# A change to a kernel

A Trainium2 kernel in raw Bass. Each change is traced through the code before it is run; then its result is given, and at the end why.

## The kernel

This version passes the check below. Parts that the changes do not touch are left out, as marked.

~~~python
from contextlib import ExitStack
import numpy as np
import concourse.bass as bass
from concourse import mybir
F32 = mybir.dt.float32
F32R = mybir.dt.float32r
BF16 = mybir.dt.bfloat16
I32 = mybir.dt.int32
U32 = mybir.dt.uint32
ALU = mybir.AluOpType
ACT = mybir.ActivationFunctionType
AX_X = mybir.AxisListType.X
P = 128
EPS = 1e-5
FLOOR = 0.25
ds = bass.ds
def product(pe, out, l_hi, l_lo, r_hi, r_lo, first=True, last=True):
    pe.matmul(out, l_hi, r_hi, start=first, stop=False)
    pe.matmul(out, l_hi, r_lo, start=False, stop=False)
    return pe.matmul(out, l_lo, r_hi, start=False, stop=last)
# ... lines 21 to 23 left out
def attention_phase(nc, d, x, cT_in, wmod, wqkv, wo, mask):
    NB, S, H = x.shape
    D = P
    HC = H // P
    NT = S // P
    NBLK = S // 512
    GQ = 256
# ... lines 31 to 34 left out
    with ExitStack() as ctx:
        sb = lambda n, s, t: ctx.enter_context(nc.sbuf_tensor(n, s, t))
        sem = lambda n: ctx.enter_context(nc.semaphore(n))
        bank = [ctx.enter_context(nc.psum_tensor(f"a_bank{i}", [P, 512], F32)) for i in range(8)]
        s_bank, t_bank, o_bank = bank[0:4], bank[4:6], bank[6:8]
        rows, ident = d.mod_rows, d.ident
        X = sb("X", [P, 2, NT, H], F32)
# ... lines 42 to 53 left out
        mv = sb("mv", [P, NT, 2], F32)
        veps = sb("veps", [P, NT], F32)
        rstd = sb("rstd", [P, NT], F32)
# ... lines 57 to 68 left out
        flat = prob[:, :, :].rearrange("p a s -> p (a s)")
        wmod_sb = flat[:, 0:HC * 6 * H].rearrange("p (k n) -> p k n", k=HC)
        w_raw = flat[:, HC * 6 * H:HC * (6 * H + 3 * D)].rearrange("p (k n) -> p k n", k=HC)
# ... lines 72 to 84 left out
        x_loaded = sem("x_loaded")
# ... lines 86 to 88 left out
        w_split = sem("w_split")
# ... lines 90 to 94 left out
        mv_done = sem("mv_done")
        veps_done = sem("veps_done")
        rstd_done = sem("rstd_done")
# ... lines 98 to 379 left out
            def aggregate(n):
                hold(dve, d, stats_done, NT * n + NT)
                for t in range(NT):
                    dve.bn_aggr(mv[:, t, :], stats[:, t, :]).then_inc(mv_done, 1)
            def normalise(n, buffer):
                dve.wait_ge(rstd_done, n + 1)
                for t in range(NT):
                    dve.tensor_scalar(xhat[:, t, :], X[:, buffer, t, :], mv[:, t, 0:1], rstd[:, t:t + 1],
                                      ALU.subtract, ALU.mult).then_inc(xhat_done, 1)
# ... lines 389 to 502 left out
def inside(n, count):
    return not isinstance(n, int) or 0 <= n < count
def split_weights(eng, raw, hi, lo, done, n):
# ... lines 506 to 512 stand in the diff
    sem = lambda n: ctx.enter_context(nc.semaphore(f"{tag}_{n}"))
# ... lines 514 to 520 stand in the diff
    f.xT_mm, f.xT_hi_done, f.xT_lo_done = sem("xT_mm"), sem("xT_hi_done"), sem("xT_lo_done")
    f.gate_mm, f.up_mm, f.silu_done, f.prod_done = sem("gate_mm"), sem("up_mm"), sem("silu_done"), sem("prod_done")
    f.aT_mm, f.aT_hi_done, f.aT_lo_done = sem("aT_mm"), sem("aT_hi_done"), sem("aT_lo_done")
    f.y_mm, f.y_out, f.rows_ready = sem("y_mm"), sem("y_out"), sem("rows_ready")
    flat = lambda t, par: t[:, par, :, :].rearrange("p c t -> p (c t)")
    def pe_turn_rows(pe, m, par, rows):
# ... lines 527 to 533 stand in the diff
        pe.wait_ge(f.prod_done, m + 1)
        if inside(m - 1, count):
            pe.wait_ge(f.aT_lo_done, m)
# ... lines 537 to 549 stand in the diff
            pe.wait_ge(f.y_out, m - 1)
        hi, lo = weights[2]
        for c in range(IC):
            mm = product(pe, f.y_bank[par][:, 0:H], aT_hi[:, par, c, :], aT_lo[:, par, c, :], hi(c), lo(c),
                         c == 0, c == IC - 1)
# ... lines 555 to 561 stand in the diff
    def act_silu(act, m, par):
        act.wait_ge(f.gate_mm, m + 1)
# ... lines 564 to 570 stand in the diff
        dve.tensor_tensor(flat(aT_lo, par), a_bank[:, 0:I], flat(aT_hi, par).bitcast(F32),
                          ALU.subtract).then_inc(f.aT_lo_done, 1)
    def dve_products(dve, m, par):
        dve.wait_ge(f.silu_done, m + 1)
        dve.wait_ge(f.up_mm, m + 1)
        dve.tensor_tensor(prod[:, par, :], silu_g[:, par, :], u_bank[:, 0:I], ALU.mult).then_inc(f.prod_done, 1)
    f.pe_turn_rows, f.pe_turn_products, f.pe_gate_up, f.pe_down = pe_turn_rows, pe_turn_products, pe_gate_up, pe_down
    f.act_rows_high, f.act_products_high, f.act_silu = act_rows_high, act_products_high, act_silu
# ... lines 579 to 591 stand in the diff
    HC, IC = H // P, I // P
    E = d.E
# ... lines 594 to 605 stand in the diff
        su_hi, su_lo = sb("su_hi", [P, HC, I], F32R), sb("su_lo", [P, HC, I], F32R)
        sd_hi, sd_lo = sb("sd_hi", [P, IC, H], F32R), sb("sd_lo", [P, IC, H], F32R)
# ... lines 608 to 637 stand in the diff
        route, rank_mm, placed = sem("route"), sem("rank_mm"), sem("placed")
        sent = [sem(f"sent{g}") for g in range(len(d.groups) - 1)]
        z_v = x1.rearrange("(b t p) h -> b p t h", p=P, t=TB)
        block = ctx.enter_context(nc.Block())
# ... lines 642 to 647 stand in the diff
            peeled = 4 if g == 0 else 2
            for n in range(first, first + peeled):
# ... lines 650 to 785 stand in the diff
                                  ALU.mult).then_inc(f.y_out, 1)
            def shared_out(m, par):
# ... lines 788 to 877 stand in the diff
    IC = I // P
    NBLK = d.blocks
    W = HC * I
    with ExitStack() as ctx:
        sb = lambda n, s, t: ctx.enter_context(nc.sbuf_tensor(n, s, t))
        sem = lambda n: ctx.enter_context(nc.semaphore(n))
        f = gated_blocks(ctx, nc, d, "e", NBLK, H, I)
        w_raw = sb("e_w_raw", [P, 3 * W], F32)
# ... lines 886 to 890 left out
        count = sb("count", [P, E], F32)
# ... lines 892 to 897 left out
        shift = sb("shift", [P, E + 1], F32)
# ... lines 899 to 908 left out
        w_loaded, w_split = sem("e_w_loaded"), sem("e_w_split")
        zeroed, padded, moving = sem("zeroed"), sem("padded"), sem("moving")
        plan, last_sent = sem("plan"), sem("last_sent")
# ... lines 912 to 917 left out
        half = lambda m, par: m // 2 if isinstance(m, int) else (m - par) // 2
        def steps(eng, step):
# ... lines 920 to 931 left out
        def _(sp):
            for m, src in enumerate((gate_w, up_w, down_w)):
                sp.dma_start(w_raw[:, W * m:W * m + W], src[0].rearrange("p a b -> p (a b)")).then_inc(first_loaded, 16)
            sp.wait_ge(zeroed, 2)
            sp.dma_start(d.x_rows[d.spare_row:d.spare_row + P * E, :].rearrange("(e p) h -> p e h", p=P),
                         zeros[:].unsqueeze(1).to_broadcast([P, E, H])).then_inc(padded, 16)
            sp.wait_ge(free_known, 1)
            for e in range(E):
                row = sp.value_load(free_i[0:1, e:e + 1], min_val=0, max_val=d.all_rows - P)
# ... lines 941 to 947 stand in the diff
            def store(m, par):
                sp.wait_ge(f.y_out, m + 1)
                rows = slice(P * m, P * m + P) if isinstance(m, int) else ds(P * m, P)
                sp.dma_start(d.y_rows[rows, :], y[:, par, :]).then_inc(y_stored[par], 16)
            def step(n, par):
                if inside(n + 2, NBLK):
                    hold(sp, d, f.xT_mm, n + 1)
                    load(n + 2, par)
                if inside(n - 2, NBLK):
                    store(n - 2, par)
# ... lines 958 to 1001 left out
            def step(n, par):
                if inside(n - 2, NBLK):
                    output(n - 2, par)
                if inside(n - 1, NBLK):
                    f.act_products_high(act, n - 1, 1 - par)
                if inside(n + 1, NBLK):
                    f.act_rows_high(act, n + 1, 1 - par)
                f.act_silu(act, n, par)
# ... lines 1010 to 1023 left out
            def step(n, par):
                if par == 0:
                    who[:] = experts(n // 2 if isinstance(n, int) else half(n, 0))
                e = who[2 + par]
                if inside(n - 2, NBLK):
                    f.pe_down(pe, n - 2, par, weights(who[par]))
                if inside(n - 1, NBLK):
                    f.pe_turn_products(pe, n - 1, 1 - par)
                if inside(n + 1, NBLK):
                    turn_rows(n + 1, 1 - par)
                pe.wait_ge(w_split, 2 * e + 2)
                f.pe_gate_up(pe, n, par, weights(e))
# ... lines 1036 to 1047 left out
        def _(dve):
            p = [0]
            def op(ins):
                ins.then_inc(plan, 1)
                p[0] += 1
                dve.wait_ge(plan, p[0])
# ... lines 1054 to 1089 left out
            def step(n, par):
                if inside(n - 1, NBLK):
                    f.dve_products_low(dve, n - 1, 1 - par)
                if inside(n + 1, NBLK):
                    f.dve_rows_low(dve, n + 1, 1 - par)
                f.dve_products(dve, n, par)
# ... lines 1096 to 1098 left out
def last_phase(nc, d, shared_gate, shared_up, shared_down, out):
    H = out.shape[3]
    I = shared_gate.shape[2]
    HC, IC = H // P, I // P
    NT, TB = d.NT, d.NT // d.NB
    EARLY = TB * d.early
    LATE = NT - EARLY
    DEPTH = 4
    with ExitStack() as ctx:
        sb = lambda n, s, t: ctx.enter_context(nc.sbuf_tensor(n, s, t))
        sem = lambda n: ctx.enter_context(nc.semaphore(n))
# ... lines 1110 to 1112 left out
        g_raw, g_hi, g_lo = (matrix("l_g_" + n, HC, I, t) for n, t in (("raw", F32), ("hi", F32R), ("lo", F32R)))
        u_raw, u_hi, u_lo = (matrix("l_u_" + n, HC, I, t) for n, t in (("raw", F32), ("hi", F32R), ("lo", F32R)))
        w_raw, w_hi, w_lo = (matrix("l_d_" + n, IC, H, t) for n, t in (("raw", F32), ("hi", F32R), ("lo", F32R)))
        y1, y2 = sb("y1", [P, 2, DEPTH, H], F32), sb("y2", [P, 2, DEPTH, H], F32)
        first = sb("first", [P, 2, 2, H], F32)
# ... lines 1118 to 1130 stand in the diff
        stored = sem("stored")
        weights = ((g_raw, g_hi, g_lo), (u_raw, u_hi, u_lo), (w_raw, w_hi, w_lo))
        block = ctx.enter_context(nc.Block())
        def tile(g, i):
            return EARLY * g + i
# ... lines 1136 to 1150 left out
        def _(sp):
            for n, src in enumerate((shared_gate, shared_up, shared_down)):
                sp.dma_start(weights[n][0][:], src).then_inc(w_loaded[n], 16)
            for i in range(LATE // 4):
                for g in range(2):
                    n = tile(g, 4 * i)
                    sp.wait_ge(out_done[g], 4 * i + 4)
                    sp.dma_start(out[n // TB, :, n % TB:n % TB + 4, :], d.Z[:, n:n + 4, :]).then_inc(stored, 16)
            sp.wait_ge(stored, 16 * (NT // 4))
        @block.scalar
        def _(act):
            def normalise(i):
                if i >= 2:
# ... lines 1164 to 1170 stand in the diff
                    act.wait_ge(both_done[g], i - 1)
# ... lines 1172 to 1178 stand in the diff
                act.wait_ge(w_loaded[n], 16)
                act.activation(hi[:], raw[:], ACT.Copy).then_inc(w_high, 1)
            f.act_rows_high(act, 0, 0)
            for i in range(LATE):
# ... lines 1183 to 1196 left out
        def _(pe):
            columns = [(lambda c: g_hi[:, c, :], lambda c: g_lo[:, c, :]),
                       (lambda c: u_hi[:, c, :], lambda c: u_lo[:, c, :]),
                       (lambda c: w_hi[:, c, :], lambda c: w_lo[:, c, :])]
            def step(i, par):
                if inside(i - 2, LATE):
                    f.pe_down(pe, i - 2, par, columns)
                if inside(i - 1, LATE):
                    f.pe_turn_products(pe, i - 1, 1 - par)
                if inside(i + 1, LATE):
                    f.pe_turn_rows(pe, i + 1, 1 - par, h[:, 1 - par, :])
                f.pe_gate_up(pe, i, par, columns)
# ... lines 1209 to 1221 left out
        def _(dve):
            def scale(i):
                row = d.mod_rows[:, tile(1, i) // TB, 2 * H:3 * H]
                dve.wait_ge(norm_done, i + 1)
                dve.tensor_tensor(scaled[:, i % 2, :], norm[:, i % 2, :], row, ALU.mult).then_inc(scaled_done, 1)
            def shift(i):
                row = d.mod_rows[:, tile(1, i) // TB, H:2 * H]
                dve.wait_ge(scaled_done, i + 1)
                if i >= 2:
                    dve.wait_ge(f.xT_mm, i - 1)
                dve.tensor_tensor(h[:, i % 2, :], scaled[:, i % 2, :], row, ALU.add).then_inc(f.rows_ready, 1)
# ... lines 1233 to 1238 left out
            def add_shared(i):
                dve.wait_ge(both_done[1], i + 1)
                dve.wait_ge(f.y_mm, i + 1)
                dve.tensor_tensor(with_shared[:, i % 2, :], f.y_bank[i % 2][:, 0:H], both[:, 1, i % 2, :],
                                  ALU.add).then_inc(f.y_out, 1)
            def gate(g, i):
# ... lines 1245 to 1248 left out
                src = with_shared[:, i % 2, :] if g else both[:, 0, i % 2, :]
                dve.tensor_tensor(gated[:, g, i % 2, :], src, gate_row(tile(g, i)), ALU.mult).then_inc(gated_done[g], 1)
            def output(g, i):
# ... lines 1252 to 1259 stand in the diff
            for n, (raw, hi, lo) in enumerate(weights):
                dve.wait_ge(w_high, n + 1)
                dve.tensor_tensor(lo[:], raw[:], hi[:].bitcast(F32), ALU.subtract).then_inc(w_split, 1)
            f.dve_rows_low(dve, 0, 0)
            for i in range(LATE):
# ... lines 1265 to 1304 left out
    d.before = sb("before", [P, P], BF16)
    d.ones = sb("ones", [P, P], BF16)
    d.codes = sb("codes", [P, E], F32)
# ... lines 1308 to 1332 left out
def layer(nc, x, mask, cT_in, wmod, wqkv, wo, shared_gate, shared_up, shared_down, router_w, router_bias,
          gate_w, up_w, down_w, out):
    d = Namespace()
    NB, S, H = x.shape
    E = router_w.shape[2]
    T = NB * S
    TOP = 2
    d.NB, d.NT, d.E = NB, T // P, E
# ... lines 1341 to 1345 left out
    d.x1 = nc.dram_tensor("x1", (T, H), F32, kind="Internal").ap()
    d.x_rows = nc.dram_tensor("x_rows", (d.all_rows, H), F32, kind="Internal").ap()
    d.y_rows = nc.dram_tensor("y_rows", (d.blocks * P, H), F32, kind="Internal").ap()
    with ExitStack() as ctx:
        sb = lambda n, s, t: ctx.enter_context(nc.sbuf_tensor(n, s, t))
        sem = lambda n: ctx.enter_context(nc.semaphore(n))
# ... lines 1352 to 1360 stand in the diff
        d.score = sb("score", [P, TOP, T // P], F32)
        d.s_gate = sem("s_gate")
# ... lines 1363 to 1365 left out
        constants(nc, d, sb, sem, E, d.blocks)
        attention_phase(nc, d, x, cT_in, wmod, wqkv, wo, mask)
# ... lines 1368 to 1374 stand in the diff
def kernel(**inputs):
    from concourse import bacc
# ... lines 1377 to 1379 left out
    H = a["wmod"].shape[0]
    E, _, I = a["ffn_gate_w"].shape
# ... lines 1382 to 1408 left out
~~~

## The check

Each version is built for the chip and then run in the instruction-level simulator with its race detector on. The run must end, and the outputs must be finite and agree with the reference within bounds. A version can fail by a data race, a semaphore race, a deadlock, NaN or inf, wrong values, a read of memory that it has not written, or a refusal by the build. The simulator fills memory that was never written with NaN and refuses most reads of bytes that still belong to an earlier tile. The race detector takes semaphore waits and drains, with what follows from them, as order. Queue order serves between TensorE's matmuls and transposes, except in the row-tile case below; on another engine it does not order a compute instruction's write after an earlier compute instruction's read, whatever the distance. It also counts as data races, when nothing orders them, two engines on one PSUM bank and 32-partition quadrant, reads included; two matmuls from different row tiles of one tiling mode into one bank and quadrant; and two Pool instructions in which different Q7 cores both read or both write the same 16 partitions, the cores being counted from each operand's start partition. A wait on an engine's compute instruction covers its earlier compute instructions. Most reads of SBUF or PSUM bytes last written under another tensor's name are refused, padding included.

## Change 1, to the kernel above

~~~diff
--- before.py
+++ after.py
@@ -506,7 +506,7 @@
     eng.tensor_copy(hi, raw).then_inc(done, 1)
     eng.wait_ge(done, n + 1)
     eng.tensor_tensor(lo, raw, hi.bitcast(F32), ALU.subtract).then_inc(done, 1)
-def gated_blocks(ctx, nc, d, tag, count, H, I):
+def gated_blocks(ctx, nc, d, tag, count, H, I, streams=1):
     HC, IC = H // P, I // P
     f = Namespace()
     sb = lambda n, s, t: ctx.enter_context(nc.sbuf_tensor(f"{tag}_{n}", s, t))
@@ -514,7 +514,7 @@
     f.bank = [ctx.enter_context(nc.psum_tensor(f"{tag}_bank{i}", [P, 512], F32)) for i in range(8)]
     g_bank, u_bank, a_bank, x_bank = f.bank[0:4]
     f.y_bank = f.bank[4:6]
-    xT_hi, xT_lo = sb("xT_hi", [P, 2, HC, P], F32R), sb("xT_lo", [P, 2, HC, P], F32R)
+    xT_hi, xT_lo = sb("xT_hi", [P, 2, streams * HC, P], F32R), sb("xT_lo", [P, 2, streams * HC, P], F32R)
     f.xT_hi, f.xT_lo = xT_hi, xT_lo
     silu_g, prod = sb("silu_g", [P, 2, I], F32), sb("prod", [P, 2, I], F32)
     aT_hi, aT_lo = sb("aT_hi", [P, 2, IC, P], F32R), sb("aT_lo", [P, 2, IC, P], F32R)
@@ -527,7 +527,7 @@
         pe.wait_ge(f.rows_ready, f.ready_at(m))
         if inside(m - 1, count):
             pe.wait_ge(f.xT_lo_done, m)
-        for c in range(HC):
+        for c in range(streams * HC):
             mm = pe.transpose(x_bank[:, P * c:P * c + P], rows[:, P * c:P * c + P], d.ident[:])
         mm.then_inc(f.xT_mm, 1)
     def pe_turn_products(pe, m, par):
@@ -537,13 +537,18 @@
         for c in range(IC):
             mm = pe.transpose(a_bank[:, P * c:P * c + P], prod[:, par, P * c:P * c + P], d.ident[:])
         mm.then_inc(f.aT_mm, 1)
-    def pe_gate_up(pe, m, par, weights):
+    def pe_gate_up(pe, m, par, weights, beside=iter(())):
         pe.wait_ge(f.xT_lo_done, m + 1)
         for out, hi, lo, done in ((g_bank, *weights[0], f.gate_mm), (u_bank, *weights[1], f.up_mm)):
             for c in range(HC):
-                mm = product(pe, out[:, 0:I], xT_hi[:, par, c, :], xT_lo[:, par, c, :], hi(c), lo(c),
-                             c == 0, c == HC - 1)
-            mm.then_inc(done, 1)
+                x_hi, x_lo = xT_hi[:, par, c, :], xT_lo[:, par, c, :]
+                for k, (l, w) in enumerate(((x_hi, hi(c)), (x_hi, lo(c)), (x_lo, hi(c)))):
+                    mm = pe.matmul(out[:, 0:I], l, w, start=(c == 0 and k == 0), stop=(c == HC - 1 and k == 2))
+                    if c == HC - 1 and k == 2:
+                        mm.then_inc(done, 1)
+                    small = next(beside, None)
+                    if small:
+                        small()
     def pe_down(pe, m, par, weights):
         pe.wait_ge(f.aT_lo_done, m + 1)
         if inside(m - 2, count):
@@ -555,7 +560,7 @@
         mm.then_inc(f.y_mm, 1)
     def act_rows_high(act, m, par):
         act.wait_ge(f.xT_mm, m + 1)
-        act.activation(flat(xT_hi, par), x_bank[:, 0:H], ACT.Copy).then_inc(f.xT_hi_done, 1)
+        act.activation(flat(xT_hi, par), x_bank[:, 0:streams * H], ACT.Copy).then_inc(f.xT_hi_done, 1)
     def act_products_high(act, m, par):
         act.wait_ge(f.aT_mm, m + 1)
         act.activation(flat(aT_hi, par), a_bank[:, 0:I], ACT.Copy).then_inc(f.aT_hi_done, 1)
@@ -564,7 +569,7 @@
         act.activation(silu_g[:, par, :], g_bank[:, 0:I], ACT.Silu).then_inc(f.silu_done, 1)
     def dve_rows_low(dve, m, par):
         dve.wait_ge(f.xT_hi_done, m + 1)
-        dve.tensor_tensor(flat(xT_lo, par), x_bank[:, 0:H], flat(xT_hi, par).bitcast(F32),
+        dve.tensor_tensor(flat(xT_lo, par), x_bank[:, 0:streams * H], flat(xT_hi, par).bitcast(F32),
                           ALU.subtract).then_inc(f.xT_lo_done, 1)
     def dve_products_low(dve, m, par):
         dve.wait_ge(f.aT_hi_done, m + 1)
@@ -579,13 +584,15 @@
     f.dve_rows_low, f.dve_products_low, f.dve_products = dve_rows_low, dve_products_low, dve_products
     return f
 def dispatch(pool, d, h_rows, g, sent):
-    TB = h_rows.shape[1]
     first, size = d.groups[g]
-    for n in range(first, first + size):
-        for k in range(2):
-            pool.indirect_dma_start(
-                d.x_rows, bass.IndirectOffsetOnAxis(ap=d.place_i[:, k, n:n + 1], axis=0),
-                h_rows[:, n % TB, :], None).then_inc(sent, 16)
+    CHUNK = h_rows.shape[2]
+    for i in range(first, first + size):
+        for half in range(2):
+            n = d.steps * half + i
+            for k in range(2):
+                pool.indirect_dma_start(
+                    d.x_rows, bass.IndirectOffsetOnAxis(ap=d.place_i[:, k, n:n + 1], axis=0),
+                    h_rows[:, half, i % CHUNK, :], None).then_inc(sent, 16)
 def shared_phase(nc, d, x1, shared_gate, shared_up, shared_down, router_w, router_bias):
     N, H = x1.shape
     I = shared_gate.shape[2]
@@ -594,12 +601,13 @@
     NB = d.NB
     NT = N // P
     TB = NT // NB
-    EARLY = TB * d.early
+    STEPS = d.steps
+    CHUNK = TB // 2
     Z, rows = d.Z, d.mod_rows
     with ExitStack() as ctx:
         sb = lambda n, s, t: ctx.enter_context(nc.sbuf_tensor(n, s, t))
         sem = lambda n: ctx.enter_context(nc.semaphore(n))
-        f = gated_blocks(ctx, nc, d, "s", NT, H, I)
+        f = gated_blocks(ctx, nc, d, "s", STEPS, H, I, streams=2)
         f.ready_at = lambda m: m + 1
         l_bank, r_bank = f.bank[6], f.bank[7]
         sg_hi, sg_lo = sb("sg_hi", [P, HC, I], F32R), sb("sg_lo", [P, HC, I], F32R)
@@ -608,30 +616,32 @@
         rw_raw = sb("rw_raw", [P, HC, E], F32)
         rw_hi, rw_lo = sb("rw_hi", [P, HC, E], F32R), sb("rw_lo", [P, HC, E], F32R)
         bias = sb("bias", [P, E], F32)
-        h_rows = [sb("h_rows", [P, TB, H], F32), d.last_rows]
-        w_raw = d.last_rows[:, :, :].rearrange("p t h -> p (t h)")
+        h_rows = [sb("h_rows", [P, 2, CHUNK, H], F32), d.last_rows]
+        w_raw = d.last_rows[:, :, :, :].rearrange("p s t h -> p (s t h)")
         raw = lambda o, a, b: w_raw[:, o:o + a * b].rearrange("p (a b) -> p a b", a=a)
         sg_raw, su_raw, sd_raw = raw(0, HC, I), raw(HC * I, HC, I), raw(2 * HC * I, IC, H)
-        h = sb("h", [P, 2, H], F32)
-        norm = sb("norm", [P, 2, H], F32)
-        scaled = sb("scaled", [P, 2, H], F32)
+        h = sb("h", [P, 2, 2, H], F32)
+        norm = sb("norm", [P, 2, 2, H], F32)
+        scaled = sb("scaled", [P, 2, 2, H], F32)
         gy = sb("gy", [P, 2, H], F32)
-        mv, rstd = d.mv, d.rstd
+        mv, rstd, offset = d.mv, d.rstd, d.offset
         veps = sb("s_veps", [P, NT], F32)
-        three = lambda n, t=F32: sb(n, [P, TB, E], t)
+        three = lambda n, t=F32: sb(n, [P, CHUNK, 2, E], t)
         logits, probs = three("logits"), three("probs")
         same, coded, pick1, rest, pick2, chosen = (three(n) for n in ("same", "coded", "pick1", "rest", "pick2", "chosen"))
         chosen_bf = three("chosen_bf", BF16)
         slot = three("slot")
-        best1, code1, best2, code2 = (sb(n, [P, TB], F32) for n in ("best1", "code1", "best2", "code2"))
-        total = sb("total", [P, TB], F32)
+        best1, code1, best2, code2 = (sb(n, [P, CHUNK, 2], F32) for n in ("best1", "code1", "best2", "code2"))
+        total = sb("total", [P, CHUNK, 2], F32)
         base = d.base
         w_loaded = [sem(f"s_w_loaded{i}") for i in range(5)]
-        x_loaded = sem("s_x_loaded")
+        x_loaded = [sem(f"s_x_loaded{b}") for b in range(NB)]
+        x_first = sem("s_x_first")
         w_high, w_split = sem("s_w_high"), sem("s_w_split")
         weights = ((rw_raw[:], rw_hi, rw_lo), (sg_raw, sg_hi, sg_lo), (su_raw, su_hi, su_lo), (sd_raw, sd_hi, sd_lo))
         WEIGHT_DMA = (0, 2, 3, 4)
         mv_done, veps_done, rstd_done = sem("s_mv_done"), sem("s_veps_done"), sem("s_rstd_done")
+        offset_done = sem("s_offset_done")
         norm_done, scaled_done, copied = sem("norm_done"), sem("scaled_done"), sem("copied")
         gy_done = sem("gy_done")
         logit_mm, logit_done, prob_done = sem("logit_mm"), sem("logit_done"), sem("prob_done")
@@ -642,6 +652,8 @@
         CHOSEN = 13
         SCORED = CHOSEN + 4
         ROUTE = SCORED + 6
+        FEW = 4
+        ORDER = [b + NB // 2 * half for b in range(NB // 2) for half in range(2)]
         def pairs(eng, g, step, behind_first=None):
             first, size = d.groups[g]
             b = first // TB
@@ -650,136 +662,181 @@
                 step(n, n % 2, b)
                 if n == first and g and behind_first:
                     behind_first(g - 1)
-            with eng.Fori(peeled // 2, size // 2 - 1) as i:
-                step(2 * i + first, 0, b)
-                step(2 * i + (first + 1), 1, b)
+            if size > peeled + 2:
+                with eng.Fori(peeled // 2, size // 2 - 1) as i:
+                    step(2 * i + first, 0, b)
+                    step(2 * i + (first + 1), 1, b)
             step(first + size - 2, 0, b)
             step(first + size - 1, 1, b)
-        def shared(n, b):
-            return 0 <= n < EARLY if isinstance(n, int) else b < d.early
         def tile(n):
             return n if isinstance(n, int) else ds(n, 1)
         def span(n):
             return slice(n, n + 1) if isinstance(n, int) else ds(n, 1)
         def batch(n, b):
             return n // TB if isinstance(n, int) else b
+        def both_halves(b, o):
+            return rows[:, b:b + NB // 2 + 1:NB // 2, o:o + H]
         @block.sync
         def _(sp):
+            for half in range(2):
+                b = NB // 2 * half
+                sp.dma_start(Z[:, TB * b:TB * b + FEW, :], z_v[b, :, 0:FEW, :]).then_inc(x_first, 16)
             for n, (dst, src) in enumerate(((rw_raw[:], router_w), (bias[:], router_bias.to_broadcast([P, E])),
                                             (sg_raw, shared_gate), (su_raw, shared_up), (sd_raw, shared_down))):
                 sp.dma_start(dst, src).then_inc(w_loaded[n], 16)
-            for b in range(NB):
-                sp.dma_start(Z[:, TB * b:TB * b + TB, :], z_v[b]).then_inc(x_loaded, 16)
-                sp.wait_ge(x_loaded, 16 * (b + 1))
+            for b in ORDER:
+                o = FEW if b % (NB // 2) == 0 else 0
+                sp.dma_start(Z[:, TB * b + o:TB * b + TB, :], z_v[b, :, o:TB, :]).then_inc(x_loaded[b], 16)
+            for b in ORDER:
+                sp.wait_ge(x_loaded[b], 16)
         @block.gpsimd
         def _(pool):
-            for b in range(NB):
+            for n, b in enumerate(ORDER):
                 tb = slice(TB * b, TB * b + TB)
-                pool.wait_ge(mv_done, TB * (b + 1))
+                pool.wait_ge(mv_done, TB * (n + 1))
                 pool.tensor_scalar(veps[:, tb], mv[:, tb, 1], EPS, None, ALU.add).then_inc(veps_done, 1)
-                pool.wait_ge(veps_done, b + 1)
+                pool.wait_ge(veps_done, n + 1)
                 pool.tensor_tensor(rstd[:, tb], veps[:, tb], d.minus_half[:], ALU.pow).then_inc(rstd_done, 1)
             for g, (first, size) in enumerate(d.groups[:-1]):
                 pool.wait_ge(placed, 2 * g + 2)
                 pool.wait_ge(copied, first + size)
-                dispatch(pool, d, h_rows[first // TB % 2], g, sent[g])
+                dispatch(pool, d, h_rows[first // CHUNK % 2], g, sent[g])
             for g, (first, size) in enumerate(d.groups[:-1]):
-                pool.wait_ge(sent[g], 32 * size)
+                pool.wait_ge(sent[g], 64 * size)
         @block.scalar
         def _(act):
+            def normalise(m, par, b):
+                if isinstance(m, int) and m == 0:
+                    act.wait_ge(x_first, 32)
+                if isinstance(m, int) and m == FEW:
+                    for k in (b, b + NB // 2):
+                        act.wait_ge(x_loaded[k], 16)
+                if isinstance(m, int) and m % TB == 0:
+                    act.wait_ge(offset_done, 2 * b + 2)
+                    if m:
+                        for k in (b, b + NB // 2):
+                            act.wait_ge(x_loaded[k], 16)
+                for half in range(2):
+                    n = m + STEPS * half
+                    if inside(m - 2, STEPS) and not half:
+                        act.wait_ge(scaled_done, m - 1)
+                    if isinstance(m, int):
+                        src, scale, shift = Z[:, n, :], rstd[:, n:n + 1], offset[:, n:n + 1]
+                    else:
+                        src, scale, shift = Z[:, ds(n, 1), :], rstd[:, ds(n, 1)], offset[:, ds(n, 1)]
+                    act.activation(norm[:, par, half, :], src, ACT.Identity, scale=scale, bias=shift
+                                   ).then_inc(norm_done, 1)
             def copy_rows(m, par, b):
                 act.wait_ge(f.rows_ready, m + 1)
-                if isinstance(m, int) and m == TB:
-                    act.wait_ge(w_split, 4)
-                if isinstance(m, int) and m % TB == 0 and b >= 2:
-                    for g, (first, size) in enumerate(d.groups):
-                        if first // TB == b - 2:
-                            act.wait_ge(sent[g], 32 * size)
-                act.activation(h_rows[b % 2][:, tile(m - TB * b), :], h[:, par, :], ACT.Copy).then_inc(copied, 1)
+                if isinstance(m, int):
+                    chunk, place = m // CHUNK, m % CHUNK
+                    if m == CHUNK:
+                        act.wait_ge(w_split, 4)
+                    if place == 0 and chunk >= 2:
+                        for g, (first, size) in enumerate(d.groups):
+                            if first // CHUNK == chunk - 2:
+                                act.wait_ge(sent[g], 64 * size)
+                else:
+                    chunk = now[0]
+                    place = m - CHUNK * chunk
+                act.activation(h_rows[chunk % 2][:, :, tile(place), :], h[:, par, :, :], ACT.Copy).then_inc(copied, 1)
             def step(n, par, b):
-                if shared(n - 1, b):
+                if inside(n - 1, STEPS):
                     f.act_products_high(act, n - 1, 1 - par)
-                if inside(n + 1, NT):
+                if inside(n + 1, STEPS):
                     f.act_rows_high(act, n + 1, 1 - par)
-                if shared(n, b):
-                    f.act_silu(act, n, par)
-                if inside(n + 2, NT):
+                if inside(n + 3, STEPS):
+                    normalise(n + 3, 1 - par, batch(n + 3, b))
+                f.act_silu(act, n, par)
+                if inside(n + 2, STEPS):
                     copy_rows(n + 2, par, batch(n + 2, b))
+            now = [0]
+            normalise(0, 0, 0)
             for n, (raw_w, hi, lo) in enumerate(weights):
                 act.wait_ge(w_loaded[WEIGHT_DMA[n]], 16)
                 act.activation(hi[:], raw_w, ACT.Copy).then_inc(w_high, 1)
+            normalise(1, 1, 0)
             copy_rows(0, 0, 0)
+            f.act_rows_high(act, 0, 0)
+            normalise(2, 0, 0)
             copy_rows(1, 1, 0)
-            f.act_rows_high(act, 0, 0)
             for g, (first, size) in enumerate(d.groups):
+                now[0] = first // CHUNK
                 pairs(act, g, step)
                 act.wait_ge(logit_done, first + size)
-                act.activation(probs[:, first % TB:first % TB + size], logits[:, first % TB:first % TB + size],
-                               ACT.Sigmoid).then_inc(prob_done, 1)
+                own = slice(first % CHUNK, first % CHUNK + size)
+                act.activation(probs[:, own], logits[:, own], ACT.Sigmoid).then_inc(prob_done, 1)
+            f.act_products_high(act, STEPS - 1, 1)
         @block.tensor
         def _(pe):
             columns = [(lambda c: sg_hi[:, c, :], lambda c: sg_lo[:, c, :]),
                        (lambda c: su_hi[:, c, :], lambda c: su_lo[:, c, :]),
                        (lambda c: sd_hi[:, c, :], lambda c: sd_lo[:, c, :])]
             def router(n, par):
-                if inside(n - 1, NT):
+                def small(half, c, k):
+                    x = (f.xT_lo if k == 2 else f.xT_hi)[:, par, HC * half + c, :]
+                    w = (rw_lo if k == 1 else rw_hi)[:, c, :]
+                    mm = pe.matmul(l_bank[:, E * half:E * half + E], x, w, start=(c == 0 and k == 0),
+                                   stop=(c == HC - 1 and k == 2))
+                    if half == 1 and c == HC - 1 and k == 2:
+                        mm.then_inc(logit_mm, 1)
+                return iter([lambda half=half, c=c, k=k: small(half, c, k)
+                             for half in range(2) for c in range(HC) for k in range(3)])
+            def step(n, par, b):
+                if inside(n - 2, STEPS):
+                    f.pe_down(pe, n - 2, par, columns)
+                if inside(n - 1, STEPS):
+                    f.pe_turn_products(pe, n - 1, 1 - par)
+                if inside(n + 1, STEPS):
+                    f.pe_turn_rows(pe, n + 1, 1 - par, flat(h, 1 - par))
+                if inside(n - 1, STEPS):
                     pe.wait_ge(logit_done, n)
-                pe.wait_ge(f.xT_lo_done, n + 1)
-                for c in range(HC):
-                    mm = product(pe, l_bank[:, 0:E], f.xT_hi[:, par, c, :], f.xT_lo[:, par, c, :],
-                                 rw_hi[:, c, :], rw_lo[:, c, :], c == 0, c == HC - 1)
-                mm.then_inc(logit_mm, 1)
-            def step(n, par, b):
-                if shared(n - 2, b):
-                    f.pe_down(pe, n - 2, par, columns)
-                if shared(n - 1, b):
-                    f.pe_turn_products(pe, n - 1, 1 - par)
-                if inside(n + 1, NT):
-                    f.pe_turn_rows(pe, n + 1, 1 - par, h[:, 1 - par, :])
-                if shared(n, b):
-                    f.pe_gate_up(pe, n, par, columns)
-                router(n, par)
+                f.pe_gate_up(pe, n, par, columns, router(n, par))
+            flat = lambda t, par: t[:, par, :, :].rearrange("p s h -> p (s h)")
             def ranks(g):
                 first, size = d.groups[g]
                 pe.wait_ge(route, ROUTE * g + CHOSEN)
-                flat = chosen_bf[:, first % TB:first % TB + size, :].rearrange("p t e -> p (t e)")
-                W = size * E
-                pe.matmul(r_bank[:, 0:W], d.before[:], flat, start=True, stop=False)
-                for s in range(1, size):
-                    pe.matmul(r_bank[:, E * s:W], d.ones[:], flat[:, 0:W - E * s], start=False, stop=s == size - 1)
-                for t in range(size):
-                    mm = pe.matmul(r_bank[:, W:W + E], d.ones[:], flat[:, E * t:E * t + E],
-                                   start=(t == 0), stop=(t == size - 1))
+                picks = chosen_bf[:, first % CHUNK:first % CHUNK + size].rearrange("p t s e -> p (t s e)")
+                W = 2 * size * E
+                pe.matmul(r_bank[:, 0:W], d.before[:], picks, start=True, stop=False)
+                for s in range(1, 2 * size):
+                    pe.matmul(r_bank[:, E * s:W], d.ones[:], picks[:, 0:W - E * s], start=False,
+                              stop=s == 2 * size - 1)
+                for t in range(2 * size):
+                    mm = pe.matmul(r_bank[:, W:W + E], d.ones[:], picks[:, E * t:E * t + E],
+                                   start=(t == 0), stop=(t == 2 * size - 1))
                 mm.then_inc(rank_mm, 1)
-            f.pe_turn_rows(pe, 0, 0, h[:, 0, :])
+            f.pe_turn_rows(pe, 0, 0, flat(h, 0))
             pe.wait_ge(w_split, 4)
             for g in range(len(d.groups)):
                 pairs(pe, g, step, ranks)
             ranks(len(d.groups) - 1)
+            f.pe_down(pe, STEPS - 2, 0, columns)
+            f.pe_turn_products(pe, STEPS - 1, 1)
+            f.pe_down(pe, STEPS - 1, 1, columns)
         @block.vector
         def _(dve):
-            def normalise(m, par, b):
-                if isinstance(m, int) and m % TB == 0:
-                    dve.wait_ge(rstd_done, b + 1)
-                    dve.wait_ge(x_loaded, 16 * (b + 1))
-                dve.tensor_scalar(norm[:, par, :], Z[:, tile(m), :], mv[:, tile(m), 0:1], rstd[:, span(m)],
-                                  ALU.subtract, ALU.mult).then_inc(norm_done, 1)
-                dve.wait_ge(norm_done, m + 1)
-                dve.tensor_tensor(scaled[:, par, :], norm[:, par, :], rows[:, b, 2 * H:3 * H],
+            def scale(m, par, b):
+                dve.wait_ge(norm_done, 2 * m + 2)
+                dve.tensor_tensor(scaled[:, par, :, :], norm[:, par, :, :], both_halves(b, 2 * H),
                                   ALU.mult).then_inc(scaled_done, 1)
             def shift(m, par, b):
                 dve.wait_ge(scaled_done, m + 1)
-                if inside(m - 2, NT):
+                if inside(m - 2, STEPS):
                     dve.wait_ge(f.xT_mm, m - 1)
                     dve.wait_ge(copied, m - 1)
-                dve.tensor_tensor(h[:, par, :], scaled[:, par, :], rows[:, b, H:2 * H],
+                dve.tensor_tensor(h[:, par, :, :], scaled[:, par, :, :], both_halves(b, H),
                                   ALU.add).then_inc(f.rows_ready, 1)
-            def add_logits(n, b):
+            def add_logits(n):
                 if isinstance(n, int) and n == 0:
                     dve.wait_ge(w_loaded[1], 16)
                 dve.wait_ge(logit_mm, n + 1)
-                dve.tensor_tensor(logits[:, tile(n - TB * b), :], l_bank[:, 0:E], bias[:],
-                                  ALU.add).then_inc(logit_done, 1)
+                place = n % CHUNK if isinstance(n, int) else ds(n - CHUNK * now[0], 1)
+                out = logits[:, place].rearrange("p s e -> p (s e)") if isinstance(n, int) else \
+                    logits[:, place].rearrange("p o s e -> p (o s e)")
+                dve.tensor_tensor(out.rearrange("p (s e) -> p s e", s=2),
+                                  l_bank[:, 0:2 * E].rearrange("p (s e) -> p s e", s=2),
+                                  bias[:].unsqueeze(1).to_broadcast([P, 2, E]), ALU.add).then_inc(logit_done, 1)
             def gated(m, par, b):
                 dve.wait_ge(f.y_mm, m + 1)
                 dve.tensor_tensor(gy[:, par, :], f.y_bank[par][:, 0:H], rows[:, b, 3 * H:4 * H],
@@ -788,90 +845,108 @@
                 dve.wait_ge(f.y_out, m + 1)
                 dve.tensor_tensor(Z[:, tile(m), :], gy[:, par, :], Z[:, tile(m), :], ALU.add).then_inc(gy_done, 1)
             def step(n, par, b):
-                if inside(n + 2, NT):
-                    normalise(n + 2, par, batch(n + 2, b))
-                if shared(n - 2, b):
+                if inside(n + 2, STEPS):
+                    scale(n + 2, par, batch(n + 2, b))
+                if inside(n - 2, STEPS):
                     gated(n - 2, par, batch(n - 2, b))
-                if inside(n + 2, NT):
+                if inside(n + 2, STEPS):
                     shift(n + 2, par, batch(n + 2, b))
-                if shared(n - 2, b):
+                if inside(n - 2, STEPS):
                     shared_out(n - 2, par)
-                if shared(n - 1, b):
+                if inside(n - 1, STEPS):
                     f.dve_products_low(dve, n - 1, 1 - par)
-                if inside(n + 1, NT):
+                if inside(n + 1, STEPS):
                     f.dve_rows_low(dve, n + 1, 1 - par)
-                if shared(n, b):
-                    f.dve_products(dve, n, par)
-                add_logits(n, b)
+                f.dve_products(dve, n, par)
+                add_logits(n)
+            def halves(t, first, size):
+                return t.rearrange("p (s t) -> p t s", s=2)[:, first:first + size]
             def choose(g):
                 first, size = d.groups[g]
-                own = slice(first % TB, first % TB + size)
+                own = slice(first % CHUNK, first % CHUNK + size)
                 r = [ROUTE * g]
                 def op(ins):
                     ins.then_inc(route, 1)
                     r[0] += 1
                     dve.wait_ge(route, r[0])
-                wide = lambda v: v[:, own].unsqueeze(2).to_broadcast([P, size, E])
-                codes = d.codes[:].unsqueeze(1).to_broadcast([P, size, E])
+                three_d = lambda v: v[:, own].rearrange("p t s e -> p (t s) e")
+                two_d = lambda v: v[:, own].rearrange("p t s -> p (t s)")
+                wide = lambda v: two_d(v).unsqueeze(2).to_broadcast([P, 2 * size, E])
+                codes = d.codes[:].unsqueeze(1).to_broadcast([P, 2 * size, E])
                 dve.wait_ge(prob_done, g + 1)
-                op(dve.tensor_reduce(best1[:, own], probs[:, own], AX_X, ALU.max))
-                op(dve.tensor_tensor(same[:, own], probs[:, own], wide(best1), ALU.is_equal))
-                op(dve.tensor_tensor(coded[:, own], same[:, own], codes, ALU.mult))
-                op(dve.tensor_reduce(code1[:, own], coded[:, own], AX_X, ALU.max))
-                op(dve.tensor_tensor(pick1[:, own], coded[:, own], wide(code1), ALU.is_equal))
-                op(dve.scalar_tensor_tensor(out=rest[:, own], in0=pick1[:, own], scalar=-4.0, in1=probs[:, own],
+                op(dve.tensor_reduce(two_d(best1), three_d(probs), AX_X, ALU.max))
+                op(dve.tensor_tensor(three_d(same), three_d(probs), wide(best1), ALU.is_equal))
+                op(dve.tensor_tensor(three_d(coded), three_d(same), codes, ALU.mult))
+                op(dve.tensor_reduce(two_d(code1), three_d(coded), AX_X, ALU.max))
+                op(dve.tensor_tensor(three_d(pick1), three_d(coded), wide(code1), ALU.is_equal))
+                op(dve.scalar_tensor_tensor(out=three_d(rest), in0=three_d(pick1), scalar=-4.0, in1=three_d(probs),
                                             op0=ALU.mult, op1=ALU.add))
-                op(dve.tensor_reduce(best2[:, own], rest[:, own], AX_X, ALU.max))
-                op(dve.tensor_tensor(same[:, own], rest[:, own], wide(best2), ALU.is_equal))
-                op(dve.tensor_tensor(coded[:, own], same[:, own], codes, ALU.mult))
-                op(dve.tensor_reduce(code2[:, own], coded[:, own], AX_X, ALU.max))
-                op(dve.tensor_tensor(pick2[:, own], coded[:, own], wide(code2), ALU.is_equal))
-                op(dve.tensor_tensor(chosen[:, own], pick1[:, own], pick2[:, own], ALU.add))
-                op(dve.tensor_copy(chosen_bf[:, own], chosen[:, own]))
+                op(dve.tensor_reduce(two_d(best2), three_d(rest), AX_X, ALU.max))
+                op(dve.tensor_tensor(three_d(same), three_d(rest), wide(best2), ALU.is_equal))
+                op(dve.tensor_tensor(three_d(coded), three_d(same), codes, ALU.mult))
+                op(dve.tensor_reduce(two_d(code2), three_d(coded), AX_X, ALU.max))
+                op(dve.tensor_tensor(three_d(pick2), three_d(coded), wide(code2), ALU.is_equal))
+                op(dve.tensor_tensor(three_d(chosen), three_d(pick1), three_d(pick2), ALU.add))
+                op(dve.tensor_copy(three_d(chosen_bf), three_d(chosen)))
                 assert r[0] == ROUTE * g + CHOSEN
-                tb = slice(first, first + size)
-                op(dve.tensor_tensor(total[:, own], best1[:, own], best2[:, own], ALU.add))
-                op(dve.reciprocal(total[:, own], total[:, own]))
-                op(dve.tensor_tensor(d.score[:, 0, tb], best1[:, own], total[:, own], ALU.mult))
-                op(dve.tensor_tensor(d.score[:, 1, tb], best2[:, own], total[:, own], ALU.mult))
+                op(dve.tensor_tensor(two_d(total), two_d(best1), two_d(best2), ALU.add))
+                op(dve.reciprocal(two_d(total), two_d(total)))
+                for k, best in enumerate((best1, best2)):
+                    op(dve.tensor_tensor(halves(d.score[:, k, :], first, size), best[:, own], total[:, own], ALU.mult))
                 assert r[0] == ROUTE * g + SCORED
             def place(g):
                 first, size = d.groups[g]
-                own = slice(first % TB, first % TB + size)
+                own = slice(first % CHUNK, first % CHUNK + size)
                 r = [ROUTE * g + SCORED]
                 def op(ins):
                     ins.then_inc(route, 1)
                     r[0] += 1
                     dve.wait_ge(route, r[0])
-                tb = slice(first, first + size)
+                three_d = lambda v: v[:, own].rearrange("p t s e -> p (t s) e")
                 dve.wait_ge(rank_mm, g + 1)
-                W = size * E
-                op(dve.tensor_tensor(slot[:, own], r_bank[:, 0:W].rearrange("p (t e) -> p t e", e=E),
-                                     base[:, g, :].unsqueeze(1).to_broadcast([P, size, E]), ALU.add))
+                W = 2 * size * E
+                op(dve.tensor_tensor(three_d(slot), r_bank[:, 0:W].rearrange("p (t e) -> p t e", e=E),
+                                     base[:, g, :].unsqueeze(1).to_broadcast([P, 2 * size, E]), ALU.add))
                 op(dve.tensor_tensor(base[:, g + 1, :], r_bank[:, W:W + E], base[:, g, :], ALU.add))
                 for k, pick in enumerate((pick1, pick2)):
-                    op(dve.tensor_tensor(coded[:, own], slot[:, own], pick[:, own], ALU.mult))
-                    op(dve.tensor_reduce(d.place[:, k, tb], coded[:, own], AX_X, ALU.add))
-                    dve.tensor_copy(d.place_i[:, k, tb], d.place[:, k, tb]).then_inc(placed, 1)
+                    op(dve.tensor_tensor(three_d(coded), three_d(slot), three_d(pick), ALU.mult))
+                    op(dve.tensor_reduce(halves(d.place[:, k, :], first, size), coded[:, own], AX_X, ALU.add))
+                    dve.tensor_copy(halves(d.place_i[:, k, :], first, size),
+                                    halves(d.place[:, k, :], first, size)).then_inc(placed, 1)
                 assert r[0] == ROUTE * (g + 1)
             def aggregate(b):
                 for t in range(TB * b, TB * b + TB):
                     dve.bn_aggr(mv[:, t, :], d.stats1[:, t, :]).then_inc(mv_done, 1)
-            aggregate(0)
+            def offsets(n, b):
+                tb = slice(TB * b, TB * b + TB)
+                dve.wait_ge(rstd_done, n + 1)
+                dve.scalar_tensor_tensor(out=offset[:, tb], in0=mv[:, tb, 0], scalar=-1.0, in1=rstd[:, tb],
+                                         op0=ALU.mult, op1=ALU.mult).then_inc(offset_done, 1)
+            now = [0]
+            for b in ORDER:
+                aggregate(b)
             dve.tensor_copy(base[:, 0, :], d.first_row[:, 0:E]).then_inc(d.base_set, 1)
+            offsets(0, ORDER[0])
+            offsets(1, ORDER[1])
+            scale(0, 0, 0)
+            shift(0, 0, 0)
             for n, (raw_w, hi, lo) in enumerate(weights):
                 dve.wait_ge(w_high, n + 1)
                 dve.tensor_tensor(lo[:], raw_w, hi[:].bitcast(F32), ALU.subtract).then_inc(w_split, 1)
-            for n in range(2):
-                normalise(n, n, 0)
-                shift(n, n, 0)
+            scale(1, 1, 0)
+            shift(1, 1, 0)
             f.dve_rows_low(dve, 0, 0)
-            for b in range(1, NB):
-                aggregate(b)
-            for g in range(len(d.groups)):
+            for n in range(2, NB):
+                offsets(n, ORDER[n])
+            for g, (first, size) in enumerate(d.groups):
+                now[0] = first // CHUNK
                 pairs(dve, g, step, place)
                 choose(g)
             place(len(d.groups) - 1)
+            f.dve_products_low(dve, STEPS - 1, 1)
+            for n in (STEPS - 2, STEPS - 1):
+                gated(n, n % 2, n // TB)
+                shared_out(n, n % 2)
 def experts_phase(nc, d, gate_w, up_w, down_w):
     E, _, HC, I = gate_w.shape
     H = HC * P
@@ -941,7 +1016,7 @@
                 sp.dma_start(d.x_rows[ds(row, P), :], zeros[:]).then_inc(padded, 16)
             sp.wait_ge(padded, 16 * (E + 1))
             sp.wait_ge(plan, PLAN)
-            sp.wait_ge(last_sent, 32 * d.groups[-1][1])
+            sp.wait_ge(last_sent, 64 * d.groups[-1][1])
             def load(m, par):
                 row = first_row(sp, m)
                 sp.dma_start(h[:, par, :], d.x_rows[ds(row, P), :]).then_inc(h_in[par], 16)
@@ -1118,13 +1193,12 @@
         both = sb("both", [P, 2, 2, H], F32)
         with_shared = sb("with_shared", [P, 2, H], F32)
         gated = sb("l_gated", [P, 2, 2, H], F32)
-        offset = sb("offset", [P, LATE], F32)
         norm = sb("l_norm", [P, 2, H], F32)
         scaled = sb("l_scaled", [P, 2, H], F32)
         h = sb("l_h", [P, 2, H], F32)
         w_loaded = [sem(f"l_w_loaded{i}") for i in range(3)]
         w_high, w_split = sem("l_w_high"), sem("l_w_split")
-        offset_done, norm_done, scaled_done = sem("offset_done"), sem("l_norm_done"), sem("l_scaled_done")
+        norm_done, scaled_done = sem("l_norm_done"), sem("l_scaled_done")
         y_in = [[sem(f"y_in{g}_{i}") for i in range(DEPTH)] for g in range(2)]
         two = lambda n: [sem(n + "_early"), sem(n + "_late")]
         first_done, both_done, gated_done, out_done = (two(n) for n in ("first", "both", "gated", "out_done"))
@@ -1164,7 +1238,7 @@
                     act.wait_ge(scaled_done, i - 1)
                 n = tile(1, i)
                 act.activation(norm[:, i % 2, :], d.Z[:, n, :], ACT.Identity, scale=d.rstd[:, n:n + 1],
-                               bias=offset[:, i:i + 1]).then_inc(norm_done, 1)
+                               bias=d.offset[:, n:n + 1]).then_inc(norm_done, 1)
             def first_score(g, i):
                 act.wait_ge(y_in[g][i % DEPTH], 32 * (i // DEPTH) + 32)
                 if i >= 2:
@@ -1172,7 +1246,6 @@
                 n = tile(g, i)
                 act.activation(first[:, g, i % 2, :], y1[:, g, i % DEPTH, :], ACT.Copy,
                                scale=d.score[:, 0, n:n + 1]).then_inc(first_done[g], 1)
-            act.wait_ge(offset_done, 1)
             normalise(0)
             normalise(1)
             for n, (raw, hi, lo) in enumerate(weights):
@@ -1252,8 +1325,6 @@
                 n = tile(g, i)
                 dve.wait_ge(gated_done[g], i + 1)
                 dve.tensor_tensor(d.Z[:, n, :], gated[:, g, i % 2, :], d.Z[:, n, :], ALU.add).then_inc(out_done[g], 1)
-            dve.scalar_tensor_tensor(out=offset[:], in0=d.mv[:, EARLY:, 0], scalar=-1.0, in1=d.rstd[:, EARLY:],
-                                     op0=ALU.mult, op1=ALU.mult).then_inc(offset_done, 1)
             for i in range(2):
                 scale(i)
                 shift(i)
@@ -1352,9 +1423,10 @@
         d.mod_rows = sb("mod_rows", [P, NB, 4 * H], F32)
         d.stats1 = sb("stats1", [P, T // P, 6], F32)
         d.early = NB // 2
-        TB = T // P // NB
-        d.groups = [(TB * b, TB) for b in range(d.early)]
-        d.groups += [(n, TB // 2) for n in range(TB * d.early, T // P, TB // 2)]
+        d.steps = T // P // 2
+        chunk = T // P // NB // 2
+        d.groups = [(n, chunk) for n in range(0, d.steps - chunk, chunk)]
+        d.groups += [(n, chunk // 2) for n in range(d.steps - chunk, d.steps, chunk // 2)]
         d.base = sb("base", [P, len(d.groups) + 1, E], F32)
         d.place_i = sb("place_i", [P, TOP, T // P], I32)
         d.place = sb("place", [P, TOP, T // P], F32)
@@ -1368,7 +1440,8 @@
         d.Z = sb("Z", [P, T // P, H], F32)
         d.mv = sb("s_mv", [P, T // P, 2], F32)
         d.rstd = sb("s_rstd", [P, T // P], F32)
-        d.last_rows = sb("last_rows", [P, T // P // NB, H], F32)
+        d.offset = sb("s_offset", [P, T // P], F32)
+        d.last_rows = sb("last_rows", [P, 2, chunk, H], F32)
         shared_phase(nc, d, d.x1, shared_gate, shared_up, shared_down, router_w, router_bias)
         experts_phase(nc, d, gate_w, up_w, down_w)
         last_phase(nc, d, shared_gate, shared_up, shared_down, out.rearrange("b (t p) h -> b p t h", p=P))
~~~

### Trace

1. The diff, in order.
- `gated_blocks`: `streams`; xT_hi/xT_lo and the x_bank reads become `streams` wide. `pe_gate_up` issues one `small()` after each big matmul.
- `dispatch`: two halves per step, h_rows `[P, 2, CHUNK, H]`.
- `shared_phase`: STEPS steps, each holding tiles m and m+STEPS. h, norm and scaled get a half axis. `x_loaded` becomes one semaphore per batch; `x_first`, FEW and ORDER are new.
- `pairs`: a guard around Fori.
- Sync: Z loads are split. Pool: rstd in ORDER, sent target 64*size.
- ACT takes `normalise`, called three steps ahead; DVE keeps scale and shift and gains `offsets`.
- l_bank holds two router groups. choose/place use the folded t,s axis.
- Experts: `last_sent` 64. Last phase: `d.offset` replaces the local offset. `layer`: d.steps and new groups.

2. Sizes. TB = T/P/NB and CHUNK = TB/2. The g=0 group peels 4 and then always runs its last two steps, so CHUNK is at least 6 for steps not to repeat. The new guard `size > peeled + 2` matches a last group of size 4, hence CHUNK = 8 and TB = 16. The value of NB is not printed; the branches `if m: ... x_loaded[k]` and `chunk >= 2` matter only when NB is 4 or more. For NB = 4: STEPS 32, groups (0,8), (8,8), (16,8), (24,4), (28,4).

3. Does `small` run out or get left over? Big matmuls: 2 outputs × HC × 3 = 6HC. The router list: 2 halves × HC × 3 = 6HC. All are issued, and the last carries `logit_mm`.

4. Does half 1's `start=True` in l_bank damage half 0? The Trainium skill's PSUM page says it clears bits over the bank, not data. Half 0 has made its last add by then, and its columns 0:E stay. Big matmuls between them go to other banks. The bank is reused after `pe.wait_ge(logit_done, n)`. Closed.

5. Start of the pipeline. ACT: normalise(0), weights, normalise(1), copy_rows(0), rows_high(0), normalise(2), which waits `scaled_done` 1. DVE: aggregates, offsets 0 and 1, scale(0), shift(0), four lows, scale(1), shift(1), rows_low(0). PE: turn_rows(0) at rows_ready 1. Pool rstd waits only on mv_done. No cycle. At ACT step 0, normalise(3) waits scaled_done 2, given by scale(1). At step n it asks for n+2, given by scale(n+1) in DVE step n-1. The norm buffer is free then.

6. DVE reads norm after `norm_done` 2m+2, two increments per step: m=0 gives 2, m=31 gives 64. h is reused after xT_mm m-1 and copied m-1. Closed.

7. Dispatch. Each step sends 2 halves × 2 places × 16 = 64, so sent[0] reaches 512 = 64*8. copy_rows(16) comes at n=14, an int, with chunk 2; it waits sent[0]. Dispatch 0 needs place(0), issued behind n=8, and copied 8. No deadlock. m=8 comes at n=6, an int, so the w_split 4 wait before last_rows is overwritten does run.

8. Which calls of `normalise` see an integer? Its waits on the loads and on `offset_done` all stand behind `isinstance(m, int)`. Group 0: peeled n = 0..3 give m = 3..6, so `m == FEW` is met at n=1 and waits x_loaded[0] and x_loaded[2]. Fori(2,3) gives n = 4,5.
Group 1, first 8: peeled 8, 9; Fori(1,3) gives n = 10, 11, 12, 13; then the ints 14 and 15. The call is `normalise(n + 3, 1 - par, batch(n + 3, b))`.
- n = 13: m = 16, the first tile of batch 1, but as a register expression. `m % TB == 0` is not tested, and batch returns b = 0.
- n = 14: m = 17, an int, 17 % 16 = 1, no wait.
- n = 15: m = 18, no wait. No later m below 32 is a multiple of 16.
The removed version called two ahead, where m = first + size came from the int n = first + size - 2; three ahead it comes from n = first + size - 3, inside the Fori.

9. Is anything else ordering those reads? For offset and rstd: DVE runs `offsets(2)` and `offsets(3)` before its group loop, and ACT's scaled_done wait of 15 at m=16 is met by DVE instructions after them. That closes offset.
For Z: tiles 16..31 and 48..63 are written by the DMAs that increment x_loaded[1] and x_loaded[3]. The waits on these are the skipped one in ACT and SP's own `for b in ORDER: sp.wait_ge(x_loaded[b], 16)`, which signals nothing to ACT. DVE's scale reads norm and not Z, and has no x_loaded wait. mv comes from d.stats1, not Z. Having waited x_loaded[0] and [2] does not help: the skill's DMA page says two DMAs through one engine or queue are not ordered in completion, and only the full semaphore count tells of landing. So ACT's reads of Z[:, 16] and Z[:, 48] onward have no order with the DMA writes.

10. DVE's later `shared_out` writes Z[:, 16] in place; its chain runs through ACT's norm_done, which carries nothing of the DMA either, so that access is unordered too.

11. The rest. place symbolic: m = n+2 stays at most first+size-1, within `now[0]`'s chunk. r_bank columns: 2*size*E + E = 17E, the same as 16E + E before. x_bank: 2H must fit 512, and H is not printed. d.offset is written for all tiles by DVE before the last phase. rows slice b=1: 1:4:2 gives 1 and 3. These hold.

12. Forecast. The likely timing has the DMAs land long before step 13, so values would be right, but the race detector takes waits and drains as order, not timing. The unwaited Z read at m = 16 occurs on every schedule if NB is 4 or more. With NB = 2 there is no second boundary and nothing found would fail; the printed branches for later batches speak for the larger NB. A data race on Z is the expected first failure.

Verdict before the run: it fails with a data race (chance of passing: 12 in 100).

### Result

The version failed with a data race.

~~~text
RaceCondition: Single-core race (core 0)
READ(Z) without proper synchronization with prior op WRITE(Z) that updates s_x_loaded1 to 16, but this READ only waited on s_x_loaded1 >= 0. The prior op is SDMA packets on HWDGE queue of SP (qSPDynamicHW) engines 0,1,2,3,4,5,6,7,8,9,10,11,12,13,14,15 (#50 on engine 0).
Prior Instruction I-3417 :  SP DMACopy out=[dt.float32@Z_set+4096:[[16384, 128], [256, 16], [1, 256]]] in=[dt.float32@x1_set+524288:[[256, 128], [32768, 16], [1, 256]]] queue=qSPDynamicHW mode=Copy oob_is_err=True cce_op=AluOpType.bypass single_packet=False ant_dge_precooked=True  update:S[s_x_loaded1]+=16
Current Instruction I-4013 : ACT Activation out=[dt.float32@norm_set:[[1024, 128], [1, 256]]] in=[dt.float32@Z_set:R[Activation_tmp_4005][[16384, 128], [1, 256]], dt.float32@s_offset_set:R[Activation_tmp_4009][[64, 128], [1, 1]], dt.float32@s_rstd_set:R[Activation_tmp_4011][[64, 128], [1, 1]], 0] func=ActivationFunctionType.Identity  update:S[norm_done]++1
~~~

## Trying a fix

Steps 8 and 9 found this: I-4013 is ACT's `normalise` at register m, reading Z without the wait on `s_x_loaded1`; I-3417 is the SP load that raises it to 16. The waits for a later batch belong before the group whose Fori reaches it.

~~~diff
--- before.py
+++ after.py
@@ -709,12 +709,8 @@
                 if isinstance(m, int) and m == 0:
                     act.wait_ge(x_first, 32)
+                    act.wait_ge(offset_done, 2)
                 if isinstance(m, int) and m == FEW:
                     for k in (b, b + NB // 2):
                         act.wait_ge(x_loaded[k], 16)
-                if isinstance(m, int) and m % TB == 0:
-                    act.wait_ge(offset_done, 2 * b + 2)
-                    if m:
-                        for k in (b, b + NB // 2):
-                            act.wait_ge(x_loaded[k], 16)
                 for half in range(2):
                     n = m + STEPS * half
@@ -763,4 +759,9 @@
             for g, (first, size) in enumerate(d.groups):
                 now[0] = first // CHUNK
+                if first + size < STEPS and (first + size) % TB == 0:
+                    b = (first + size) // TB
+                    act.wait_ge(offset_done, 2 * b + 2)
+                    for k in (b, b + NB // 2):
+                        act.wait_ge(x_loaded[k], 16)
                 pairs(act, g, step)
                 act.wait_ge(logit_done, first + size)
~~~

Every group that ends on a batch boundary now waits for both loads and offsets of the next batch before its steps, so register values of m are covered. SP issues all Z loads without waiting for ACT, and DVE issues `offsets` before its group loop, so no cycle arises. DVE's Z accesses follow through `norm_done`. The remaining risk is a second fault in later groups or the last phase that this race hid. Chance of passing: 80 in 100.

The patched version passed the check.

The run confirms that the moved waits order ACT's reads of `Z` (not run on a chip). The patch cures the fault, but the waits stand before step 8 though first needed at 13. The `offset_done` wait for batch 1 was already implied by step 9's chain, and no run tested it alone. "Every group that ends on a batch boundary" is false: `first + size < STEPS` leaves out (28, 4), which needs none.

## Why change 1 failed

The deciding rule comes from the race message and the Trainium skill's DMA page: only the full semaphore count shows that a DMA's data landed, so each first read of a loaded batch has to be ordered behind a wait for a full count that covers its load, on its own engine or through a chain. The kernel before had the same kind of integer guard in DVE's `normalise`, but called it two steps ahead, so the boundary fell in one of the two last steps of a group, which stand outside the Fori. A chip has the same hazard, though the load may usually land in time (not run).

The trace in hindsight. Step 8 decided it by listing which values of m reach `normalise` as integers, and step 9 excluded every other order for `Z`. The NB = 4, CHUNK = 8 of step 2 rested on a value not printed and an inference from the guard; the shapes in the message confirm them: rows of 16384 elements with H = 256 give 64 tiles, and one load covers 16. They also settle step 11's doubt, since 2H = 512 fits the bank, and step 12's NB = 2 case does not arise. Step 5's "Pool rstd waits only on mv_done" leaves out its wait on `veps_done`, which Pool's own preceding instruction raises, so no cycle follows. Step 10's second access, the in-place write in `shared_out`, is ordered in the patched version, through the x_loaded waits and the `norm_done` chain.

To carry over. When a call's lead over the loop step changes, list for each group which boundary indices arrive as integers and which as loop registers. A wait guarded by `isinstance(m, int)` vanishes if the boundary moves into the Fori and arrives as a loop register.
